# A change to a kernel

A Trainium2 kernel in Tile for eight cores. Each change is traced through the code before it is run; then its result is given, and at the end why.

## The inputs

From the reference program:

~~~python
kernel_name = 'mk_adaln_d1_jaxref_r4_b4c9d0'
~~~

The reference program's inputs, by name, type and shape, before any split over the cores:

~~~text
L0_attn_x: bfloat16 [1, 4096, 256]
L0_attn_Wq: bfloat16 [256, 256]
L0_attn_bq: bfloat16 [256]
L0_attn_Wk: bfloat16 [256, 256]
L0_attn_bk: bfloat16 [256]
L0_attn_Wv: bfloat16 [256, 256]
L0_attn_bv: bfloat16 [256]
L0_attn_Wo: bfloat16 [256, 256]
L0_attn_bo: bfloat16 [256]
L0_ffn_gate_w: bfloat16 [256, 8]
L0_ffn_gate_b: bfloat16 [8]
L0_ffn_W1: bfloat16 [8, 256, 1024]
L0_ffn_b1: bfloat16 [8, 1024]
L0_ffn_W2: bfloat16 [8, 1024, 256]
L0_ffn_b2: bfloat16 [8, 256]
L0_c: bfloat16 [1, 256]
L0_wmod: bfloat16 [256, 1536]
~~~

## The kernel

This version passes the check below. Parts that the changes do not touch are left out, as marked.

~~~python
import concourse.bass as bass
import concourse.tile as tile
from concourse import mybir
from concourse.kernels.custom_comms.mesh import (
    tile_mesh_allgather_device,
    tile_mesh_alltoall_device,
)
from concourse.masks import make_identity
F32 = mybir.dt.float32
BF = mybir.dt.bfloat16
OP = mybir.AluOpType
AF = mybir.ActivationFunctionType
GROUPS = [list(range(8))]
S, D, HD = 4096, 256, 16
NB = 8
E, FF = 8, 1024
BLK = [(0, 128), (1024, 128), (2048, 128), (3072, 64), (3584, 64)]
JOF = [next(j for j, (q0, T) in enumerate(BLK) if q0 <= 512 * b < q0 + 8 * T) for b in range(NB)]
PART = [(512 * b - BLK[JOF[b]][0]) // 512 for b in range(NB)]
END, MID, IDLE = "end", "mid", "idle"
LAST = 71
SHIFT = 0.25
def input_shard_spec():
    return {}
def recompute(tc, ins, out):
    nc = tc.nc
    x = ins["L0_attn_x"]
    NT = S // 128
    from contextlib import ExitStack
    kmn = "(k p) n -> p k n"
    with ExitStack() as es:
# ... lines 32 to 34 left out
        def bank(dt=F32):
            return ps.tile([128, 512 if dt == F32 else 1024], dt, name="bank", tag="bank", bufs=6)
        def row(src, n, name):
            t = c.tile([128, n], BF, name=name)
            nc.sync.dma_start(out=t[:], in_=src.to_broadcast([128, n]))
            return t
        wm = {}
        for n in ("Wq", "Wk", "Wv", "Wo"):
            wm[n] = c.tile([128, 2, D], BF, name="rc" + n)
            nc.sync.dma_start(out=wm[n][:], in_=ins["L0_attn_" + n].rearrange(kmn, p=128))
        bh = c.tile([16, 2, 16], BF, name="rcbh")
# ... lines 46 to 51 left out
        ident = c.tile([128, 128], BF, name="rcid")
        make_identity(nc, ident[:])
        mhalf = c.tile([128, 1], F32, name="rcmh")
        nc.vector.memset(mhalf[:], -0.5)
        pidx = c.tile([128, 1], mybir.dt.int32, name="rcpi")
        nc.gpsimd.iota(pidx[:], pattern=[[0, 1]], base=0, channel_multiplier=1)
        pf = c.tile([128, 1], F32, name="rcpf")
        nc.vector.tensor_copy(pf[:], pidx[:])
        mod = c.tile([128, 6, D], F32, name="rcmod")
        with tc.sbuf_pool(name="rc_m", bufs=1) as m:
            cc = m.tile([128, 2], BF, name="rccc")
            nc.sync.dma_start(out=cc[:], in_=ins["L0_c"][0, :].rearrange("(k p) -> p k", p=128))
            wmod = m.tile([128, 2, 1536], BF, name="rcwm")
            nc.sync.dma_start(out=wmod[:], in_=ins["L0_wmod"].rearrange(kmn, p=128))
            th = m.tile([128, 2], F32, name="rcth")
            nc.scalar.activation(th[:], cc[:], AF.Tanh, scale=0.5)
            nc.vector.tensor_scalar(th[:], th[:], 0.5, 0.5, OP.mult, OP.add)
            sc = m.tile([128, 2], BF, name="rcsc")
            nc.vector.tensor_tensor(sc[:], th[:], cc[:], OP.mult)
            scb = m.tile([128, 2, 128], BF, name="rcsb")
            nc.vector.tensor_copy(scb[:], sc[:].unsqueeze(2).to_broadcast([128, 2, 128]))
            for i in range(3):
                mp = bank()
                for k in range(2):
                    nc.tensor.matmul(mp[:], scb[:, k], wmod[:, k, 512 * i:512 * i + 512], start=(k == 0), stop=(k == 1))
                nc.vector.tensor_copy(mod[:, 2 * i:2 * i + 2].rearrange("p a d -> p (a d)"), mp[:])
            for i in (1, 4):
                nc.vector.tensor_scalar(mod[:, i], mod[:, i], 1.0, None, OP.add)
            for i in (2, 5):
                sgn = m.tile([128, D], F32, name=f"rcsg{i}")
                nc.vector.tensor_scalar(sgn[:], mod[:, i], 0.0, 2.0, OP.is_ge, OP.mult)
                nc.vector.tensor_scalar(sgn[:], sgn[:], -1.0, None, OP.add)
                ab = m.tile([128, D], F32, name=f"rcab{i}")
                nc.vector.tensor_tensor(ab[:], mod[:, i], sgn[:], OP.mult)
                nc.vector.scalar_tensor_tensor(mod[:, i], ab[:], 0.25, sgn[:], OP.max, OP.mult)
        def normalise(xin, scale, shift):
            st = w.tile([128, 6], F32, name="rcst")
            nc.vector.bn_stats(st[:], xin)
            mv = w.tile([128, 2], F32, name="rcmv")
            nc.vector.bn_aggr(mv[:], st[:])
            ve = w.tile([128, 1], F32, name="rcve")
            nc.vector.tensor_scalar(ve[:], mv[:, 1:2], 1e-5, None, OP.add)
            rs = w.tile([128, 1], F32, name="rcrs")
            nc.gpsimd.tensor_tensor(rs[:], ve[:], mhalf[:], OP.pow)
            h = w.tile([128, D], F32, name="rch")
            nc.vector.tensor_scalar(h[:], xin, mv[:, 0:1], rs[:], OP.subtract, OP.mult)
            nc.vector.tensor_tensor(h[:], h[:], mod[:, scale], OP.mult)
            hb = w.tile([128, D], BF, name="rchb")
            nc.vector.tensor_tensor(hb[:], h[:], mod[:, shift], OP.add)
            return hb
        def flip(src, dst):
            tp = bank(BF)
            for k in range(2):
                nc.tensor.transpose(tp[:, 128 * k:128 * k + 128], src[:, 128 * k:128 * k + 128], ident[:])
            nc.vector.tensor_copy(dst, tp[:, 0:256].rearrange("p (k t) -> p k t", k=2))
        attn = c.tile([128, NT, D], BF, name="rcat")
        with tc.sbuf_pool(name="rc_a", bufs=1) as a:
            hT = a.tile([128, 2, S], BF, name="rchT")
            v = a.tile([128, NT, D], BF, name="rcv")
            with tc.For_i(0, NT, 1) as t:
                xt = w.tile([128, D], BF, name="rcx")
                nc.sync.dma_start(out=xt[:], in_=x[0, bass.ds(t * 128, 128), :])
                hb = normalise(xt[:], 1, 0)
                hl = w.tile([128, 2, 128], BF, name="rchl")
# ... lines 116 to 120 left out
                vb = w.tile([128, D], BF, name="rcvb")
                nc.vector.tensor_tensor(vb[:], vp[:, 0:D], bv[:], OP.add)
                nc.vector.tensor_copy(v[:, bass.ds(t, 1), :], vb[:].unsqueeze(1))
            ki = a.tile([128, S], mybir.dt.int32, name="rcki")
            nc.gpsimd.iota(ki[:], pattern=[[1, S]], base=-128, channel_multiplier=0)
            kf = a.tile([128, S], F32, name="rckf")
            nc.vector.tensor_copy(kf[:], ki[:])
            qkT = [a.tile([16, S], BF, name=f"rcqk{i}") for i in range(2)]
            qrow = a.tile([128, 1], F32, name="rcqr")
            sm = a.tile([128, S], F32, name="rcsm")
            with tc.For_i(0, 16, 1) as h:
                wh = w.tile([128, 2, 2, 16], BF, name="rcwh")
                for i, n in enumerate(("Wq", "Wk")):
                    nc.vector.tensor_copy(wh[:, i], wm[n][:, :, bass.ds(h * 16, 16)])
                vh = w.tile([128, NT, 16], BF, name="rcvh")
                nc.vector.tensor_copy(vh[:], v[:, :, bass.ds(h * 16, 16)])
                bc = w.tile([16, 2, 1], F32, name="rcbc")
# ... lines 138 to 145 left out
                with tc.For_i(0, NT, 1) as t:
                    ql = w.tile([16, 128], BF, name="rcql")
# ... lines 148 to 154 left out
                    mx = w.tile([128, 1], F32, name="rcmx")
                    nc.vector.tensor_reduce(mx[:], sm[:], mybir.AxisListType.X, OP.max)
                    nc.vector.tensor_scalar(mx[:], mx[:], -0.25, None, OP.mult)
                    p = w.tile([128, S], BF, name="rcpp")
                    dn = w.tile([128, 1], F32, name="rcdn")
                    nc.scalar.activation(p[:], sm[:], AF.Exp, scale=0.25, bias=mx[:], accum_out=dn[:])
                    pT = w.tile([128, NT, 128], BF, name="rcpT")
# ... lines 162 to 169 left out
                    rd = w.tile([128, 1], F32, name="rcrd")
                    nc.vector.reciprocal(rd[:], dn[:])
                    nc.vector.tensor_scalar(attn[:, bass.ds(t, 1), bass.ds(h * 16, 16)], op_[:, 0:16].unsqueeze(1), rd[:], None, OP.mult)
        with tc.sbuf_pool(name="rc_f", bufs=1) as f:
            w1 = f.tile([128, E, 2, FF], BF, name="rcw1")
            w2 = f.tile([128, E, 8, D], BF, name="rcw2")
# ... lines 176 to 178 left out
            gw = f.tile([128, 2, E], BF, name="rcgw")
            nc.sync.dma_start(out=gw[:], in_=ins["L0_ffn_gate_w"].rearrange(kmn, p=128))
            b1r = f.tile([64, 128], BF, name="rcb1r")
            nc.sync.dma_start(out=b1r[:], in_=ins["L0_ffn_b1"].rearrange("e (f p) -> (e f) p", p=128))
            b2 = f.tile([128, E, D], BF, name="rcb2")
# ... lines 184 to 187 left out
            b1 = f.tile([128, 64], F32, name="rcb1")
            nc.vector.tensor_copy(b1[:], bp[:, 0:64])
            ii = f.tile([128, E], mybir.dt.int32, name="rcii")
            nc.gpsimd.iota(ii[:], pattern=[[1, E]], base=0, channel_multiplier=0)
            iof = f.tile([128, E], F32, name="rcio")
            nc.vector.tensor_copy(iof[:], ii[:])
            with tc.For_i(0, NT, 1) as t:
                xt = w.tile([128, D], BF, name="rcx")
                nc.sync.dma_start(out=xt[:], in_=x[0, bass.ds(t * 128, 128), :])
                al = w.tile([128, D], BF, name="rcal")
                nc.vector.tensor_copy(al[:].unsqueeze(1), attn[:, bass.ds(t, 1), :])
                aT = w.tile([128, 2, 128], BF, name="rcaT")
# ... lines 200 to 203 left out
                x2 = w.tile([128, D], F32, name="rcx2")
# ... lines 205 to 208 left out
                hl = w.tile([128, 2, 128], BF, name="rchl")
# ... lines 210 to 213 left out
                gs = w.tile([128, E], F32, name="rcgs")
                nc.vector.tensor_tensor(gs[:], gp[:, 0:E], gb_[:], OP.add)
                m8 = w.tile([128, 8], F32, name="rcm8")
                nc.vector.max(m8[:], gs[:])
                i8 = w.tile([128, 8], mybir.dt.uint32, name="rci8")
                nc.vector.max_index(i8[:], m8[:], gs[:])
                i8f = w.tile([128, 2], F32, name="rci8f")
                nc.vector.tensor_copy(i8f[:], i8[:, 0:2])
                ex = w.tile([128, 1], F32, name="rcex")
                nc.vector.tensor_tensor(ex[:], m8[:, 1:2], m8[:, 0:1], OP.subtract)
                nc.scalar.activation(ex[:], ex[:], AF.Exp)
                pr = w.tile([128, 2], F32, name="rcpr")
# ... lines 226 to 228 left out
                co = [w.tile([128, E], F32, name=f"rcco{i}") for i in range(2)]
# ... lines 230 to 232 left out
                acc = w.tile([128, D], F32, name="rcacc")
                nc.vector.memset(acc[:], 0.0)
                for e in range(E):
                    hr = w.tile([128, 8, 128], BF, name="rchr", bufs=2)
# ... lines 237 to 244 left out
                    y = w.tile([128, D], F32, name="rcy")
# ... lines 246 to 248 left out
                x3 = w.tile([128, D], BF, name="rcx3")
                nc.vector.tensor_tensor(x3[:], acc[:], x2[:], OP.add)
                nc.sync.dma_start(out=out[0, bass.ds(t * 128, 128), :], in_=x3[:])
def kernel(tc: tile.TileContext, ins: dict, outs: list) -> None:
    bad = fast(tc, ins, outs)
    with tc.If(bad > 0):
        recompute(tc, ins, outs[0])
def fast(tc, ins, outs):
# ... lines 257 to 261 left out
    with ExitStack() as es:
        cst = es.enter_context(tc.sbuf_pool(name="cst", bufs=1))
        wrk = es.enter_context(tc.sbuf_pool(name="wrk", bufs=2))
        ppool = es.enter_context(tc.sbuf_pool(name="ppool", bufs=6))
        post = es.enter_context(tc.sbuf_pool(name="post", bufs=2))
# ... lines 267 to 269 left out
        xt = [cst.tile([128, 4, D], BF, name=f"xt{b}") for b in range(2)]
        xsh = cst.tile([128, 3, D], BF, name="xsh")
        def load_x(b):
            nc.sync.dma_start(out=xt[b][:], in_=x[0, b * 512:(b + 1) * 512, :].rearrange("(t p) d -> p t d", p=128))
        warm = cst.tile([128, 1], F32, name="warm")
        nc.vector.memset(warm[:], 0.0)
        bq_col = cst.tile([128, 1], BF, name="bq_col")
        nc.vector.memset(bq_col[:], 0.0)
        load_x(0)
        wqkv = cst.tile([128, 3, 2, 32], BF, name="wqkv")
        for i, n in enumerate(("Wq", "Wk", "Wv")):
            nc.sync.dma_start(out=wqkv[:, i], in_=ins["L0_attn_" + n][:, bass.ds(pid * 32, 32)].rearrange("(k p) n -> p k n", p=128))
        c_col = cst.tile([128, 2], BF, name="c_col")
# ... lines 283 to 286 left out
        wmod = cst.tile([128, 2, 1536], BF, name="wmod")
        wmr = ins["L0_wmod"].rearrange("(k p) n -> p k n", p=128)
        nc.sync.dma_start(out=wmod[:, :, 0:512], in_=wmr[:, :, 0:512])
        nc.sync.dma_start(out=xsh[:], in_=x[0, bass.ds(pid * 384 + 1024, 384), :].rearrange("(t p) d -> p t d", p=128))
        nc.sync.dma_start(out=wmod[:, :, 512:1536], in_=wmr[:, :, 512:1536])
        wo = cst.tile([128, 2, D], BF, name="wo")
        nc.sync.dma_start(out=wo[:], in_=ins["L0_attn_Wo"].rearrange("(k p) n -> p k n", p=128))
        bv_col = cst.tile([128, 2], BF, name="bv_col")
        nc.sync.dma_start(out=bv_col[:], in_=ins["L0_attn_bv"].rearrange("(k p) -> p k", p=128))
        bo_bc = cst.tile([128, D], BF, name="bo_bc")
        nc.sync.dma_start(out=bo_bc[:], in_=ins["L0_attn_bo"].rearrange("(o n) -> o n", o=1).to_broadcast([128, D]))
        xown = cst.tile([128, len(BLK), D], BF, name="xown")
        for j, (q0, T) in enumerate(BLK):
            if T == 64:
                nc.gpsimd.memset(xown[64:128, j], 0.0)
        for j, (q0, T) in enumerate(BLK):
            nc.sync.dma_start(out=xown[0:T, j], in_=x[0, bass.ds(pid * T + q0, T), :])
        gw = cst.tile([128, 2, E], BF, name="gw")
        nc.sync.dma_start(out=gw[:], in_=ins["L0_ffn_gate_w"].rearrange("(k p) n -> p k n", p=128))
        gb_bc = cst.tile([128, E], BF, name="gb_bc")
        nc.sync.dma_start(out=gb_bc[:], in_=ins["L0_ffn_gate_b"].rearrange("(o n) -> o n", o=1).to_broadcast([128, E]))
        b1r = cst.tile([64, 128], BF, name="b1r")
        nc.sync.dma_start(out=b1r[:], in_=ins["L0_ffn_b1"].rearrange("e (f p) -> (e f) p", p=128))
        b2 = cst.tile([E, D], BF, name="b2")
        nc.sync.dma_start(out=b2[:], in_=ins["L0_ffn_b2"][:, :])
        w2o = post.tile([128, 8, D], BF, name="w2o", tag="ev", bufs=2)
        nc.sync.dma_start(out=w2o[:], in_=ins["L0_ffn_W2"][bass.ds(pid, 1)].rearrange("o (f p) n -> p (o f) n", p=128))
        b1o = cst.tile([128, 8], BF, name="b1o")
        nc.sync.dma_start(out=b1o[:], in_=ins["L0_ffn_b1"][bass.ds(pid, 1)].rearrange("o (f p) -> p (o f)", p=128))
        w1 = [cst.tile([128, 2, FF], BF, name=f"w1_{e}") for e in range(E)]
        w2 = [cst.tile([128, 8, D], BF, name=f"w2_{e}") for e in range(E)]
# ... lines 318 to 321 left out
        def load_expert(after):
            if expert_loads:
                a, src = expert_loads.pop(0)
                nc.gpsimd.tensor_copy(a[0:1, 0, 0:1], after)
                nc.sync.dma_start(out=a[:], in_=src)
        rid = cst.tile([128, 1], mybir.dt.int32, name="rid")
        nc.gpsimd.iota(rid[:], pattern=[[0, 1]], base=0, channel_multiplier=1)
        sel = cst.tile([128, 2, 2, 2, 16], BF, name="sel")
        wqk = cst.tile([128, 2, 2, 2, 2, 16], BF, name="wqk")
        nc.vector.memset(wqk[:], 0.0)
        nc.vector.memset(sel[:], 0.0)
        ident = cst.tile([128, 128], BF, name="ident")
        make_identity(nc, ident[:])
        zeros = cst.tile([128, 512], BF, name="zeros")
        nc.vector.memset(zeros[:], 0.0)
        mhalf = cst.tile([128, 4], F32, name="mhalf")
        nc.gpsimd.memset(mhalf[:], -0.5)
        vaug = cst.tile([128, 32, 2, 17], BF, name="vaug")
        nc.gpsimd.memset(vaug[:, :, :, 16:17], 1.0)
        b2p = cst.tile([128, D], BF, name="b2p")
        nc.gpsimd.memset(b2p[:], 0.0)
        recs, cTs = [], []
        for j, (q0, T) in enumerate(BLK):
            recs.append(post.tile([128, 8, 32], BF, name=f"rec{j}", bufs=1))
            cTs.append(post.tile([128, 128], BF, name=f"cT{j}", bufs=1))
            nc.gpsimd.memset(cTs[j][:], 0.0)
            if T == 64:
                nc.gpsimd.memset(recs[j][64:128], 0.0)
        def mod_cols(mps, vs):
            for vi, v in enumerate(vs):
                for ch in range(2):
                    col = 2 * vi + ch
                    for k in range(2):
                        nc.tensor.matmul(mps[:, col:col + 1], wmod[:, k, 256 * v + 128 * ch:256 * v + 128 * ch + 128],
                                         sc_c[:, k:k + 1], start=(k == 0), stop=(k == 1))
            mcol = cst.tile([128, 2, 2], F32, name=f"mcol{vs[0]}")
            nc.scalar.activation(mcol[:, 0], mps[:, 0:2], AF.Copy)
            nc.scalar.activation(mcol[:, 1], mps[:, 2:4], AF.Copy, bias=1.0)
            return mcol[:, 0], mcol[:, 1]
        pst = {}
        gates = []
        def post_setup():
            sc_b = cst.tile([128, 2, 128], BF, name="sc_b")
            nc.gpsimd.tensor_copy(sc_b[:], sc_c[:].unsqueeze(2).to_broadcast([128, 2, 128]))
            mps = bank([128, 512], F32, "mps")
            pst["sb"], pst["cb"] = mod_cols(mps, (3, 4))
            yield
            for gi, v in enumerate((2, 5)):
                gps = bank([128, 512], F32, "gps")
                for k in range(2):
                    nc.tensor.matmul(gps[:, 0:D], sc_b[:, k, :], wmod[:, k, 256 * v:256 * v + 256],
                                     start=(k == 0), stop=(k == 1))
                graw = cst.tile([128, D], F32, name=f"graw{gi}", tag="graw")
                nc.vector.tensor_copy(graw[:], gps[:, 0:D])
                sgn = cst.tile([128, D], F32, name=f"sgn{gi}", tag="sgn")
                nc.vector.tensor_scalar(sgn[:], graw[:], 0.0, 2.0, OP.is_ge, OP.mult)
                nc.vector.tensor_scalar(sgn[:], sgn[:], -1.0, None, OP.add)
                nc.vector.tensor_tensor(graw[:], graw[:], sgn[:], OP.mult)
                g_ = cst.tile([128, D], F32, name=f"g{gi}")
                nc.vector.scalar_tensor_tensor(g_[:], graw[:], 0.25, sgn[:], OP.max, OP.mult)
                gates.append(g_)
                yield
            ga = gates[0]
            bvb = cst.tile([128, 2, 128], BF, name="bvb")
            nc.gpsimd.tensor_copy(bvb[:], bv_col[:].unsqueeze(2).to_broadcast([128, 2, 128]))
            bps = bank([128, 512], F32, "bps")
            for k in range(2):
                nc.tensor.matmul(bps[:, 0:D], bvb[:, k, :], wo[:, k, :], start=(k == 0), stop=(k == 1))
            boe = cst.tile([128, D], F32, name="boe")
            nc.vector.tensor_tensor(boe[:], bps[:, 0:D], bo_bc[:], OP.add)
            nc.vector.tensor_tensor(boe[:], boe[:], ga[:], OP.mult)
            wog = cst.tile([128, 2, D], BF, name="wog")
            for k in range(2):
                nc.vector.tensor_tensor(wog[:, k], wo[:, k], ga[:], OP.mult)
            xr = cst.tile([128, len(BLK), D], F32, name="xr")
            for j in range(len(BLK)):
                nc.gpsimd.tensor_tensor(xr[:, j], xown[:, j], boe[:], OP.add)
            yield
            b1ps = bank([128, 64], BF, "b1ps")
            nc.tensor.transpose(b1ps, b1r[:], ident[0:64, 0:64])
            nb1 = cst.tile([128, 64], BF, name="nb1")
            nc.vector.tensor_scalar(nb1[:], b1ps, -1.0, None, OP.mult)
            pst["wog"], pst["xr"], pst["nb1"] = wog, xr, nb1
            yield
        now = {"cyc": 0, "prev": None, "mid": False, "cleared": False}
        def bank(shape, dt, name):
            if now["mid"]:
                n = 2 if dt == F32 else 4
                t = ps_s.tile([128, n * 512], dt, name="sp")[:]
            else:
                n = 1 if dt == F32 else 2
                t = ps_m.tile([128, n * 512], dt, name="mm", tag="mm")[:]
            cols = 1
            for d in shape[1:]:
                cols *= d
            t = t[0:shape[0], 0:cols]
            return t if len(shape) == 2 else t.rearrange("p (a b) -> p a b", a=shape[1])
        X = ps_x.tile([128, 512], F32, name="X")
        XO = X[:, 0:136].rearrange("p (a c) -> p a c", c=17)
        U, W = {}, {}
        hTs = cst.tile([128, 8, 2, 384], BF, name="hTs")
        def g_ln(xin, n, hT):
            mv = wrk.tile([128, 4, 2], F32, name="mv", bufs=3)
            for t in range(n):
                st = wrk.tile([128, 6], F32, name="st", bufs=4)
                nc.vector.bn_stats(st[:], xin[:, t, :])
                nc.vector.bn_aggr(mv[:, t, :], st[:])
                if n == 3 and t == 1:
                    yield
            ve = wrk.tile([128, 4], F32, name="ve", bufs=3)
            nc.vector.tensor_scalar(ve[:, 0:n], mv[:, 0:n, 1], 1e-5, None, OP.add)
            rs = wrk.tile([128, 4], F32, name="rs", bufs=3)
            nc.gpsimd.tensor_tensor(rs[:, 0:n], ve[:, 0:n], mhalf[:, 0:n], OP.pow)
            yield
            hh = []
            for t in range(n):
                h_ = wrk.tile([128, D], BF, name="hh", bufs=8)
# ... lines 439 to 441 left out
            tp = ps_m.tile([128, 2, 4, 128], BF, name="tp", tag="mm") if n == 4 else ps_s.tile([128, 2, 8, 128], BF, name="sp")[:, :, 0:4]
# ... lines 443 to 449 left out
        def g_ln_act(xin, n, hT):
            scr = wrk.tile([128, D], BF, name="scr", bufs=1)
            sm = wrk.tile([128, 4], F32, name="sm", bufs=1)
            for t in range(n):
                nc.scalar.activation(scr[:], xin[:, t, :], AF.Copy, accum_out=sm[:, t:t + 1])
            nm = wrk.tile([128, 4], F32, name="nm", bufs=1)
            nc.gpsimd.tensor_scalar(nm[:], sm[:], -1.0 / D, 0.0, OP.mult, OP.add)
            sq = wrk.tile([128, 4], F32, name="sq", bufs=1)
            for t in range(n):
                nc.scalar.activation(scr[:], xin[:, t, :], AF.Square, bias=nm[:, t:t + 1], accum_out=sq[:, t:t + 1])
            ve = wrk.tile([128, 4], F32, name="ve", bufs=3)
            nc.gpsimd.tensor_scalar(ve[:], sq[:], 1.0 / D, 1e-5, OP.mult, OP.add)
            rs = wrk.tile([128, 4], F32, name="rs", bufs=3)
            nc.gpsimd.tensor_tensor(rs[:], ve[:], mhalf[:], OP.pow)
            nb = wrk.tile([128, 4], F32, name="nb", bufs=1)
            nc.gpsimd.tensor_tensor(nb[:], nm[:], rs[:], OP.mult)
            hh = []
            for t in range(n):
                h_ = wrk.tile([128, D], BF, name="hh", bufs=8)
                nc.scalar.activation(h_[:], xin[:, t, :], AF.Identity, scale=rs[:, t:t + 1], bias=nb[:, t:t + 1])
                hh.append(h_)
            yield
            tp = ps_m.tile([128, 2, 4, 128], BF, name="tp", tag="mm")
# ... lines 473 to 478 left out
        def g_share():
            hO = cst.tile([128, 2, 384], BF, name="hO")
            yield from g_ln(xsh, 3, [hO[:, k] for k in range(2)])
            tile_mesh_allgather_device(tc, hTs[:].rearrange("p r k f -> p r (k f)"), hO[:].rearrange("p k f -> p (k f)"),
                                       "R p f -> S p R f", replica_groups=GROUPS, stream="h")
        def g_qkv(b):
            if b < 2:
                hTl = wrk.tile([128, 2, 512], BF, name="hT")
# ... lines 487 to 494 left out
            def project_v():
                vp = ps_m.tile([128, 4, 32], F32, name="vp", tag="mm")
                for t in range(4):
                    for k in range(2):
                        nc.tensor.matmul(vp[:, t, :], hT(k, 128 * t, 128 * t + 128), wqkv[:, 2, k, :],
                                         start=(k == 0), stop=(k == 1))
                nc.vector.tensor_copy(vaug[:, 4 * b:4 * b + 4, :, 0:16], vp[:].rearrange("p t (h i) -> p t h i", h=2))
            def project_qk():
                qk = ps_s.tile([128, 2, 512], F32, name="sp")
# ... lines 504 to 506 left out
                qt_ = wrk.tile([128, 512], F32, name="qt_")
                u = cst.tile([128, 512], BF, name=f"QK{b}")
                w = cst.tile([128, 512], BF, name=f"KQ{b}")
# ... lines 510 to 524 left out
        den = cst.tile([128, NB, 8], F32, name="den")
        def kslice(g, j):
            return (U if g >= 2 else W)[j // 4][32 * g:32 * g + 32, 128 * (j % 4):128 * (j % 4) + 128]
        def groups(b):
            gs = [(512, [(0, j, 0, 4, j == 4 * b + 1)]) for j in range(4 * b + 2)]
            if b < NB - 1:
                gs.append((512, [(0, 4 * b + 2, 1, 3, True), (384, 4 * b + 4, 3, 1, True)]))
            else:
                gs.append((384, [(0, 4 * b + 2, 1, 3, True)]))
            gs.append((256, [(0, 4 * b + 3, 2, 2, True)]))
            return gs
        def scores(b, grp, par):
            width, segs = grp
            sp = ps_s.tile([128, 2, 512], F32, name="sp")
            for (c0, j, q0, nq, _) in segs:
                for h in range(2):
                    g = h + 2 * par
                    nc.tensor.matmul(sp[:, h, c0:c0 + 128 * nq], kslice(g, j),
                                     (W if g >= 2 else U)[b][32 * g:32 * g + 32, 128 * q0:128 * (q0 + nq)], start=True, stop=True)
            return sp
        def expo(grp, sp):
            width, segs = grp
            p = ppool.tile([128, 2, 512], BF, name="p")
            nc.scalar.activation(p[:, :, 0:width], sp[:, :, 0:width], AF.Exp, scale=0.25)
            for (c0, j, q0, nq, masked) in segs:
                if masked:
                    nc.gpsimd.affine_select(p[:, :, c0:c0 + 128], p[:, :, c0:c0 + 128],
                                            pattern=[[0, 2], [1, 128]], compare_op=OP.is_ge,
                                            fill=0.0, base=0, channel_multiplier=-1)
            return p
        def pv(grp, p):
            for (c0, j, q0, nq, _) in grp[1]:
                for t in range(nq):
                    for h in range(2):
                        nc.tensor.matmul(XO[:, 2 * (q0 + t) + h, :], p[:, h, c0 + 128 * t:c0 + 128 * t + 128],
                                         vaug[:, j, h, :], start=False, stop=False, skip_group_check=True)
        def finish(b):
            oraw = wrk.tile([128, 8, 17], F32, name="oraw")
# ... lines 563 to 566 left out
            rden = wrk.tile([128, 8], F32, name="rden")
            nc.vector.reciprocal(rden[:], den[:, b, :])
            j, part = JOF[b], PART[b]
            T = BLK[j][1]
            if T == 128:
                if part == 0:
                    sends[j] = post.tile([128, 8, 32], BF, name=f"send{j}", bufs=1)
# ... lines 574 to 576 left out
            else:
                sends[j] = post.tile([64, 8, 32], BF, name=f"send{j}", bufs=1)
# ... lines 579 to 590 left out
        def g_after(j):
            T = BLK[j][1]
# ... lines 593 to 597 left out
            aT = post.tile([128, 2, 128], BF, name="aT")
# ... lines 599 to 605 left out
                nc.tensor.matmul(wp[:, 0:D], aT[:, k, :], pst["wog"][:, k, :], start=(k == 0), stop=(k == 1))
            x2 = post.tile([128, D], F32, name=f"x2_{j}", bufs=1)
            nc.vector.tensor_tensor(x2[:], wp[:, 0:D], pst["xr"][:, j], OP.add)
            st = post.tile([128, 6], F32, name="pst")
            nc.vector.bn_stats(st[:], x2[:])
            mv = post.tile([128, 2], F32, name="pmv")
            nc.vector.bn_aggr(mv[:], st[:])
            ve = post.tile([128, 1], F32, name="pve")
            nc.vector.tensor_scalar(ve[:], mv[:, 1:2], 1e-5, None, OP.add)
            rs = post.tile([128, 1], F32, name="prs")
            nc.gpsimd.tensor_tensor(rs[:], ve[:], mhalf[:, 0:1], OP.pow)
            h2 = post.tile([128, D], BF, name="h2")
            nc.vector.tensor_scalar(h2[:], x2[:], mv[:, 0:1], rs[:], OP.subtract, OP.mult)
            yield MID
            yield IDLE
            tp = bank([128, 2, 128], BF, "tp2")
            ts = [tp, tp]
            if tail["on"]:
                ts[1] = bank([128, 2, 128], BF, "tp2")
            for k in range(2):
                nc.tensor.transpose(ts[k][:, k, :], h2[:, 128 * k:128 * k + 128], ident[:])
            h2T = post.tile([128, 2, 128], BF, name=f"h2T{j}", bufs=1)
            for k in range(2):
                if tail["on"] and k:
                    nc.scalar.activation(h2T[:, k, :], ts[k][:, k, :], AF.Identity, scale=pst["cb"][:, k:k + 1], bias=pst["sb"][:, k:k + 1])
                    continue
                nc.vector.tensor_scalar(h2T[:, k, :], tp[:, k, :], pst["cb"][:, k:k + 1], pst["sb"][:, k:k + 1], OP.mult, OP.add)
            st_[j]["x2"], st_[j]["h2T"] = x2, h2T
            yield MID
            ffn.append(Moe(j))
            gp = bank([128, 512], F32, "gp")
            for k in range(2):
                nc.tensor.matmul(gp[:, 0:E], h2T[:, k, :], gw[:, k, :], start=(k == 0), stop=(k == 1))
            gs = post.tile([128, E], F32, name="gs")
            nc.vector.tensor_tensor(gs[:], gp[:, 0:E], gb_bc[:], OP.add)
            m8 = post.tile([128, 8], F32, name="m8")
            i8 = post.tile([128, 8], mybir.dt.uint32, name="i8")
            nc.vector.max(m8[:], gs[:])
            nc.vector.max_index(i8[:], m8[:], gs[:])
            i8f = post.tile([128, 2], F32, name="i8f")
            nc.vector.tensor_copy(i8f[:], i8[:, 0:2])
            dm = post.tile([128, 1], F32, name="dm")
            nc.vector.tensor_tensor(dm[:], m8[:, 1:2], m8[:, 0:1], OP.subtract)
            ex = post.tile([128, 1], F32, name="ex")
            nc.scalar.activation(ex[:], dm[:], AF.Exp)
            pr = post.tile([128, 2], F32, name="pr")
            nc.vector.tensor_scalar(pr[:, 1:2], ex[:], 1.0, None, OP.add)
            nc.vector.reciprocal(pr[:, 0:1], pr[:, 1:2])
            nc.vector.tensor_tensor(pr[:, 1:2], ex[:], pr[:, 0:1], OP.mult)
            cc = post.tile([128, E], F32, name="cc")
            c2 = post.tile([128, E], F32, name="c2")
            nc.vector.tensor_scalar(c2[:], iota8[:], i8f[:, 1:2], pr[:, 1:2], OP.is_equal, OP.mult)
            nc.vector.tensor_scalar(cc[:], iota8[:], i8f[:, 0:1], pr[:, 0:1], OP.is_equal, OP.mult)
            comb = post.tile([128, E], BF, name="comb")
# ... lines 660 to 662 left out
            combB = post.tile([128, E, T], BF, name=f"combB{j}", bufs=1)
            for e0 in range(0, E, 4):
                cps = bank([128, 4, 128], F32, "cb")
                for e in range(4):
                    nc.tensor.matmul(cps[:, e, :], comb[:, e0 + e:e0 + e + 1].to_broadcast([128, 128]), ident[:], start=True, stop=True)
                if tail["on"]:
                    nc.scalar.activation(combB[:, e0:e0 + 4], cps[:, :, 0:T], AF.Copy)
                else:
                    nc.vector.tensor_copy(combB[:, e0:e0 + 4], cps[:, :, 0:T])
                st_[j]["combB"], st_[j]["experts"] = combB, e0 + 4
                yield END if e0 == 0 else MID
            cps = bank([128, 128], BF, "cp")
            nc.tensor.transpose(cps[0:E, :], comb[:], ident[:])
            cT = cTs[j]
            nc.vector.tensor_copy(cT[0:E, :], cps[0:E, :])
            st_[j]["cT"] = cT
            yield
        def g_b2p():
# ... lines 681 to 684 left out
            bO = post.tile([128, 2], BF, name="bO", bufs=1)
            nc.vector.tensor_copy(bO[:], bp[:, 0:2])
            bT = post.tile([128, E, 2], BF, name="bT", bufs=1)
# ... lines 688 to 693 left out
            for d in range(2):
                nc.tensor.transpose(bq_[0:E, 128 * d:128 * d + 128], bT[:, :, d], ident[:])
            nc.vector.tensor_tensor(b2p[0:E, :], bq_[0:E, :], b2[:], OP.add)
            yield
        ffn = []
        tail = {"on": False, "n": 0}
        class Moe:
            def __init__(self, j):
                self.j, self.T = j, BLK[j][1]
                self.nf = 512 // self.T
                self.Y = X[:, 256:512] if self.T == 128 else X[:, 256 + 128 * (j % 2):384 + 128 * (j % 2)]
                self.h2T = st_[j]["h2T"]
                self.todo = [(e, f0) for e in range(E) for f0 in range(0, 8, self.nf)]
                self.wait, self.pend = [], []
            def up(self, slot=False, force=False):
                if not self.todo or (len(self.wait) > 2 and not force):
                    return False
                T, nf = self.T, self.nf
                e, f0 = self.todo.pop(0)
                if slot:
                    hp = ps_s.tile([128, 2, 512], F32, name="sp")[:, 0].rearrange("p (f t) -> p f t", t=T)
                else:
                    hp = ps_m.tile([128, nf, T], F32, name="hp", tag="mm")[:]
                for f in range(nf):
                    for k in range(2):
                        nc.tensor.matmul(hp[:, f, :], w1[e][:, k, 128 * (f0 + f):128 * (f0 + f) + 128], self.h2T[:, k, 0:T],
                                         start=(k == 0), stop=(k == 1))
                hm = post.tile([128, nf, T], BF, name="hm", tag="hm", bufs=9)
                nc.vector.tensor_tensor(hm[:], hp, pst["nb1"][:, 8 * e + f0:8 * e + f0 + nf].unsqueeze(2).to_broadcast([128, nf, T]), OP.max)
                self.wait.append((e, f0, hm))
                self.weigh()
                return True
            def weigh(self):
                s_ = st_[self.j]
                while self.wait and self.wait[0][0] < s_.get("experts", 0):
                    e, f0, hm = self.wait.pop(0)
                    hs = post.tile([128, self.nf, self.T], BF, name="hs", tag="hs", bufs=5)
                    tail["n"] += 1
                    eng = nc.vector if tail["on"] and tail["n"] % 2 else nc.gpsimd
                    eng.tensor_tensor(hs[:], hm[:], s_["combB"][:, e:e + 1, :].to_broadcast([128, self.nf, self.T]), OP.mult)
                    self.pend.append((e, f0, hs))
            def down(self, least=3):
                self.weigh()
                if len(self.pend) < (least if self.todo or self.wait else 1):
                    return False
                T, Y = self.T, self.Y
                e, f0, hs = self.pend.pop(0)
                for f in range(self.nf):
                    ff = f0 + f
                    if T == 128:
                        nc.tensor.matmul(Y, hs[:, f, :], w2[e][:, ff, :], start=False, stop=False, skip_group_check=True)
                    else:
                        for d in range(2):
                            nc.tensor.matmul(Y[:, T * d:T * d + T], w2[e][:, ff, 128 * d:128 * d + 128], hs[:, f, :],
                                             start=False, stop=False, skip_group_check=True)
                return True
            def end(self):
                if self.todo or self.wait or self.pend or "cT" not in st_[self.j]:
                    return False
                j, T, Y = self.j, self.T, self.Y
                x2, cT = st_[j]["x2"], cTs[j]
                if T == 128:
                    nc.tensor.matmul(Y, cT[:], b2p[:], start=False, stop=False, skip_group_check=True)
                else:
                    for d in range(2):
                        nc.tensor.matmul(Y[:, T * d:T * d + T], b2p[:, 128 * d:128 * d + 128], cT[:, 0:T],
                                         start=False, stop=False, skip_group_check=True)
                x3 = post.tile([T, D], BF, name=f"x3_{j}", bufs=1)
                t_ = post.tile([T, D], F32, name="fin")
                if T == 128:
                    nc.vector.tensor_tensor(t_[:], Y, gates[1][:], OP.mult)
                else:
                    yT = post.tile([128, 2, T], BF, name="yT")
                    nc.vector.tensor_copy(yT[:], Y.rearrange("p (d t) -> p d t", d=2))
                    yp = ps_m.tile([T, D], BF, name="cp", tag="mm")
                    for d in range(2):
                        nc.tensor.transpose(yp[:, 128 * d:128 * d + 128], yT[:, d, :], ident[:])
                    nc.vector.tensor_tensor(t_[:], yp[:], gates[1][0:T], OP.mult)
                if j + 1 < len(BLK) and T == 128:
                    nc.vector.memset(Y, 0.0)
                nc.vector.tensor_tensor(x3[:], t_[:], x2[0:T], OP.add)
                ev = post.tile([T, 8, D], BF, name=f"ev{j}", tag="ev", bufs=2)
                tile_mesh_allgather_device(tc, ev[:], x3[:], "R p f -> S p R f", replica_groups=GROUPS, stream="out")
                q0 = BLK[j][0]
                nc.sync.dma_start(out=out[0, q0:q0 + 8 * T, :].rearrange("(r p) d -> p r d", p=T), in_=ev[:])
                ffn.pop(0)
                return True
        iota8i = cst.tile([128, E], mybir.dt.int32, name="iota8i")
        nc.gpsimd.iota(iota8i[:], pattern=[[1, E]], base=0, channel_multiplier=0)
        iota8 = cst.tile([128, E], F32, name="iota8")
        nc.vector.tensor_copy(iota8[:], iota8i[:])
        def step(lst):
            pos = MID if now["mid"] else END
            while lst:
                g = lst[0]
                if want.get(g, pos) != pos:
                    return False
                try:
                    r = next(g)
# ... lines 793 to 795 left out
                if r in (END, MID):
                    want[g] = r
                elif r is None:
                    want.pop(g, None)
                return r is not IDLE
            return False
        want = {}
        qkv = [g_qkv(b) for b in range(NB)]
# ... lines 804 to 809 left out
        waiting = []
        def cycle(b, ga, gb, after_scores=None):
            cyc, prev = now["cyc"], now["prev"]
            sa_ = scores(b, ga, 0)
# ... lines 814 to 824 left out
            cleared = now["cleared"]
            now["cleared"] = False
            if prev and not cleared:
                pv(prev[1], prev[2])
            work = bool(ffn) and cyc < LAST
            if work:
                ffn[0].up()
            now["mid"] = True
            projected = cyc > 2 and step(qq)
            if not projected and not (cyc > 3 and step(low)) and not step(chains) and work and len(ffn) > 1:
                if not ffn[0].up(slot=True):
                    ffn[1].up(slot=True)
            now["mid"] = False
            if prev and cleared:
                pv(prev[1], prev[2])
            if work and ffn:
                ffn[0].down()
            if prev:
                pv(prev[3], prev[4])
            if prev and prev[0] != b:
                pb_ = prev[0]
                finish(pb_)
                now["cleared"] = True
                if 64 * (PART[pb_] + 1) == BLK[JOF[pb_]][1]:
                    waiting.append((cyc + 3, g_after(JOF[pb_])))
            elif work and ffn:
                ffn[0].end()
            if not projected:
                (cyc > 1 and step(qq)) or (cyc > 3 and step(low)) or step(chains)
            now["prev"] = (b, ga, pa, gb, pb)
            now["cyc"] += 1
        def cycles(b):
            gs = groups(b)
            return [(b, gs[ci], gs[ci + 1]) for ci in range(0, len(gs), 2)]
        def rest_of_start():
            next(qkv[1])
            next(sh)
            for g in (sh, qkv[1]):
                for _ in g:
                    pass
        with tc.manual_schedule(engines={mybir.EngineType.PE, mybir.EngineType.DVE}):
            nc.tensor.matmul(X[:], zeros[:, 0:128], zeros[:], start=True, stop=False, skip_group_check=True)
            next(qkv[0])
            th = cst.tile([128, 2], F32, name="th")
            nc.scalar.activation(th[:], c_col[:], AF.Tanh, scale=0.5)
            sg = cst.tile([128, 2], F32, name="sg")
            nc.vector.tensor_scalar(sg[:], th[:], 0.5, 0.5, OP.mult, OP.add)
            sc_c = cst.tile([128, 2], BF, name="sc_c")
            nc.vector.tensor_tensor(sc_c[:], sg[:], c_col[:], OP.mult)
            mps = ps_m.tile([128, 512], F32, name="mm", tag="mm")
            sa, ca = mod_cols(mps, (0, 1))
            rb = cst.tile([128, 1], mybir.dt.int32, name="rb")
            nc.vector.tensor_scalar(rb[:], rid[:], 80, None, OP.bitwise_and)
            rbf = cst.tile([128, 1], F32, name="rbf")
            nc.vector.tensor_copy(rbf[:], rb[:])
            n1 = cst.tile([128, 1], F32, name="n1")
            nc.vector.tensor_scalar(n1[:], rbf[:], 16.0, None, OP.is_equal)
            not1 = cst.tile([128, 1], F32, name="not1")
            nc.vector.tensor_scalar(not1[:], n1[:], -1.0, 1.0, OP.mult, OP.add)
            ksh = cst.tile([128, 1], F32, name="ksh")
# ... lines 885 to 893 left out
            bqp = ps_m.tile([128, 512], F32, name="mm", tag="mm")
            nc.tensor.matmul(bqp[:, 0:1], sel[:].rearrange("p a h s i -> p (a h s i)"), bq_col[:], start=True, stop=True)
            b1q = cst.tile([128, 1], F32, name="b1q")
            nc.vector.tensor_tensor(b1q[:], bqp[:, 0:1], ksh[:], OP.add)
            t1 = cst.tile([128, 1], F32, name="t1")
# ... lines 899 to 907 left out
        with tc.manual_schedule(engines={mybir.EngineType.PE}):
# ... lines 909 to 917 left out
            lo = post.tile([128, NB * 8], F32, name="lo", bufs=1)
            dn = den[:].rearrange("p b c -> p (b c)")
            nc.vector.tensor_scalar(lo[:], dn, 1e-26, None, OP.is_ge)
            ok = post.tile([128, NB * 8], F32, name="ok", bufs=1)
            nc.vector.scalar_tensor_tensor(ok[:], dn, 1e30, lo[:], OP.is_le, OP.mult)
            okm = post.tile([128, 1], F32, name="okm", bufs=1)
            nc.vector.tensor_reduce(okm[:], ok[:], mybir.AxisListType.X, OP.min)
            okb = post.tile([128, 2], BF, name="okb", bufs=1)
            nc.vector.tensor_scalar(okb[:], okm[:].to_broadcast([128, 2]), 0.0, None, OP.is_equal)
            oka = post.tile([128, 8, 2], BF, name="oka", bufs=1)
            tile_mesh_allgather_device(tc, oka[:], okb[:], "R p f -> S p R f", replica_groups=GROUPS, stream="flag")
            tail["on"] = True
            def ffn_step(slot):
                if not ffn:
                    return False
                m = ffn[0]
                a_ = m.up(slot=slot, force=True)
                b_ = m.down(least=2)
                return a_ or b_ or m.end()
            def warm_pe(n):
                wt = ps_s.tile([128, 2, 512], F32, name="sp")
                for i in range(n):
                    nc.tensor.matmul(wt[:, 0], zeros[:, 0:128], zeros[:], start=True, stop=True)
            i = 0
            def slot():
                return i % 4 > 0
            want.clear()
            while chains or (ffn and len(ffn[0].todo) > 0):
                step(chains)
                ffn_step(slot())
                i += 1
            warm_pe(2)
            last = g_after(len(BLK) - 1)
            now["mid"] = True
            def last_step():
                with tc.high_priority():
                    next(last, None)
            def fill(n):
                nonlocal i
                for _ in range(n):
                    i += 1
                    if not ffn_step(slot()):
                        warm_pe(3)
            last_step()
            fill(1)
            last_step()
            while ffn:
                fill(1)
            fill(1)
            last_step()
            last_step()
            last_step()
            last_step()
            def up(n):
                nonlocal i
                for _ in range(n):
                    i += 1
                    ffn[0].up(slot=i % 2, force=True)
            up(6)
            last_step()
            up(1)
            last_step()
            up(1)
            last_step()
            for _ in last:
                pass
            ffn[0].down()
            ffn[0].down()
            onec = post.tile([128, 1], BF, name="onec", bufs=1)
            nc.gpsimd.memset(onec[:], 1.0)
            fp = ps_m.tile([128, 512], F32, name="mm", tag="mm")
            nc.tensor.matmul(fp[0:1, 0:16], onec[:], oka[:].rearrange("p r f -> p (r f)"), start=True, stop=True)
            fs = post.tile([1, 1], F32, name="fs", bufs=1)
            nc.vector.tensor_reduce(fs[:], fp[0:1, 0:16], mybir.AxisListType.X, OP.add)
            fi = post.tile([1, 1], mybir.dt.int32, name="fi", bufs=1)
            nc.vector.tensor_copy(fi[:], fs[:])
            while ffn:
                i += 1
                ffn_step(i % 2)
            return nc.values_load(fi[0:1, 0:1], min_val=0, max_val=2048)
~~~

## The check

Each version is built for the chip and then run in the instruction-level simulator with its race detector on. The run must end, and the outputs must be finite and agree with the reference within bounds. A version can fail by a data race, a semaphore race, a deadlock, NaN or inf, wrong values, a read of memory that it has not written, or a refusal by the build. The simulator fills memory that was never written with NaN and refuses most reads of bytes that still belong to an earlier tile. Tile gives a tile its slot at its first write; tiles of one tag take their slots in the order in which the code first writes them, while other ready work may be reordered; a deadlock over slots is found when the kernel is built.

## Change 1, to the kernel above

~~~diff
--- before.py
+++ after.py
@@ -365,6 +365,19 @@
             nc.gpsimd.tensor_copy(sc_b[:], sc_c[:].unsqueeze(2).to_broadcast([128, 2, 128]))
             mps = bank([128, 512], F32, "mps")
             pst["sb"], pst["cb"] = mod_cols(mps, (3, 4))
+            for ch in range(2):
+                for k in range(2):
+                    nc.tensor.matmul(mps[:, 8 + ch:9 + ch], wmod[:, k, 1280 + 128 * ch:1408 + 128 * ch],
+                                     sc_c[:, k:k + 1], start=(k == 0), stop=(k == 1))
+            gcol = cst.tile([128, 2], F32, name="gcol")
+            nc.vector.tensor_copy(gcol[:], mps[:, 8:10])
+            gsg = cst.tile([128, 2], F32, name="gsg")
+            nc.vector.tensor_scalar(gsg[:], gcol[:], 0.0, 2.0, OP.is_ge, OP.mult)
+            nc.vector.tensor_scalar(gsg[:], gsg[:], -1.0, None, OP.add)
+            nc.vector.tensor_tensor(gcol[:], gcol[:], gsg[:], OP.mult)
+            nc.vector.tensor_scalar(gcol[:], gcol[:], 0.25, None, OP.max)
+            nc.vector.tensor_tensor(gcol[:], gcol[:], gsg[:], OP.mult)
+            pst["gcol"] = gcol
             yield
             for gi, v in enumerate((2, 5)):
                 gps = bank([128, 512], F32, "gps")
@@ -705,7 +718,7 @@
                 self.h2T = st_[j]["h2T"]
                 self.todo = [(e, f0) for e in range(E) for f0 in range(0, 8, self.nf)]
                 self.wait, self.pend = [], []
-            def up(self, slot=False, force=False):
+            def up(self, slot=False, force=False, act=False):
                 if not self.todo or (len(self.wait) > 2 and not force):
                     return False
                 T, nf = self.T, self.nf
@@ -719,7 +732,13 @@
                         nc.tensor.matmul(hp[:, f, :], w1[e][:, k, 128 * (f0 + f):128 * (f0 + f) + 128], self.h2T[:, k, 0:T],
                                          start=(k == 0), stop=(k == 1))
                 hm = post.tile([128, nf, T], BF, name="hm", tag="hm", bufs=9)
-                nc.vector.tensor_tensor(hm[:], hp, pst["nb1"][:, 8 * e + f0:8 * e + f0 + nf].unsqueeze(2).to_broadcast([128, nf, T]), OP.max)
+                nb = pst["nb1"][:, 8 * e + f0:8 * e + f0 + nf].unsqueeze(2).to_broadcast([128, nf, T])
+                if act:
+                    hr = post.tile([128, nf, T], BF, name="hr", tag="hs", bufs=5)
+                    nc.scalar.activation(hr[:], hp, AF.Copy)
+                    nc.gpsimd.tensor_tensor(hm[:], hr[:], nb, OP.max)
+                else:
+                    nc.vector.tensor_tensor(hm[:], hp, nb, OP.max)
                 self.wait.append((e, f0, hm))
                 self.weigh()
                 return True
@@ -729,7 +748,7 @@
                     e, f0, hm = self.wait.pop(0)
                     hs = post.tile([128, self.nf, self.T], BF, name="hs", tag="hs", bufs=5)
                     tail["n"] += 1
-                    eng = nc.vector if tail["on"] and tail["n"] % 2 else nc.gpsimd
+                    eng = nc.vector if tail["on"] and tail["n"] % 4 else nc.gpsimd
                     eng.tensor_tensor(hs[:], hm[:], s_["combB"][:, e:e + 1, :].to_broadcast([128, self.nf, self.T]), OP.mult)
                     self.pend.append((e, f0, hs))
             def down(self, least=3):
@@ -759,19 +778,19 @@
                         nc.tensor.matmul(Y[:, T * d:T * d + T], b2p[:, 128 * d:128 * d + 128], cT[:, 0:T],
                                          start=False, stop=False, skip_group_check=True)
                 x3 = post.tile([T, D], BF, name=f"x3_{j}", bufs=1)
-                t_ = post.tile([T, D], F32, name="fin")
                 if T == 128:
+                    t_ = post.tile([T, D], F32, name="fin")
                     nc.vector.tensor_tensor(t_[:], Y, gates[1][:], OP.mult)
                 else:
                     yT = post.tile([128, 2, T], BF, name="yT")
-                    nc.vector.tensor_copy(yT[:], Y.rearrange("p (d t) -> p d t", d=2))
+                    nc.vector.tensor_tensor(yT[:], Y.rearrange("p (d t) -> p d t", d=2),
+                                            pst["gcol"][:].unsqueeze(2).to_broadcast([128, 2, T]), OP.mult)
                     yp = ps_m.tile([T, D], BF, name="cp", tag="mm")
                     for d in range(2):
                         nc.tensor.transpose(yp[:, 128 * d:128 * d + 128], yT[:, d, :], ident[:])
-                    nc.vector.tensor_tensor(t_[:], yp[:], gates[1][0:T], OP.mult)
                 if j + 1 < len(BLK) and T == 128:
                     nc.vector.memset(Y, 0.0)
-                nc.vector.tensor_tensor(x3[:], t_[:], x2[0:T], OP.add)
+                nc.vector.tensor_tensor(x3[:], t_[:] if T == 128 else yp[:], x2[0:T], OP.add)
                 ev = post.tile([T, 8, D], BF, name=f"ev{j}", tag="ev", bufs=2)
                 tile_mesh_allgather_device(tc, ev[:], x3[:], "R p f -> S p R f", replica_groups=GROUPS, stream="out")
                 q0 = BLK[j][0]
@@ -968,12 +987,13 @@
             last_step()
             last_step()
             last_step()
-            def up(n):
+            def up(n, act=False):
                 nonlocal i
                 for _ in range(n):
                     i += 1
-                    ffn[0].up(slot=i % 2, force=True)
-            up(6)
+                    ffn[0].up(slot=i % 2, force=True, act=act)
+            up(3, act=True)
+            up(3)
             last_step()
             up(1)
             last_step()
~~~

### Trace

1. Hunks in order.
 - `post_setup`: four matmuls into `mps` columns 8 and 9, new `cst` tiles `gcol` and `gsg` ([128,2] F32), six DVE instructions, `pst["gcol"]`.
 - `up`: an `act` flag. When set, ACT copies `hp` to a new tile `hr` (tag "hs", 5 slots) and GpSimd takes the max into `hm`.
 - `weigh`: the DVE/GpSimd split moves from `% 2` to `% 4`.
 - `end`: for T == 64, `yT` is now Y times `gcol`, and `x3` reads the PSUM tile `yp` directly. `t_` exists only for T == 128.
 - Tail: `up(6)` becomes `up(3, act=True)` and `up(3)`.

2. Columns of `mps`. `bank([128, 512], F32, "mps")` returns 512 columns whether the tile comes from `ps_s` or `ps_m`. `mod_cols` writes 0 to 3, so 8 and 9 are inside the tile and unused. The weight slices are 1280:1408 for ch=0 and 1408:1536 for ch=1, and `wmod` has 1536 columns. 256*5 = 1280 is the base that the gate loop uses for v=5. Shapes are [128,128] stationary and [128,1] moving, giving [128,1].

3. Accumulation flags. Could `start=True` on column 9 spoil column 8? The Trainium skill's page on PSUM says that a first matmul clears bits over the whole bank on the written quadrants, but not the data. Column 8 has finished with k=1 before column 9 starts, and columns 0 to 3 finished earlier. No open group loses its partial sum.

4. Bank conflict in `mps`. ACT reads columns 0:4 in `mod_cols` while PE is due to write 8:10 of the same bank. Tile tracks same-bank pairs of two engines within a tensor, so the PE write waits for ACT. Under manual PE order, can this stall for ever? The two ACT reads need only the eight earlier PE matmuls, which precede the new four, so the wait ends. The DVE copy reads only columns 8:10, both written.

5. Value of `gcol`. `gsg` = 2*(g>=0) - 1. `gcol` becomes g*gsg = |g|, then max with 0.25, then times the sign. That is the formula of `g_`, with the modulation column on partitions instead of rows. All six instructions are in DVE program order on tracked tiles; Tile adds the same-engine waits that a read-after-write needs. `pst["gcol"]` is set before the first yield of `post_setup`; `pst["nb1"]`, which every `up` reads, is set later in the same generator, so any Moe that reaches `end` finds the key.

6. `yT` in `end`. For T=64, Y is [128, 128], laid out as (d t) with the feature 128*d + p on partition p; the down matmul writes `Y[:, T * d:T * d + T]` from `w2[e][:, ff, 128 * d:...]`. Broadcasting `gcol` as [128,2,64] therefore multiplies feature 128*d+p by `gcol[p,d]`. This agrees with `gates[1]` on the transposed side. One input is PSUM, the other SBUF. Rounding to bf16 now falls after the gate, with the same relative size.

7. `x3` from `yp`. `t_[:] if T == 128 else yp[:]` evaluates only the chosen arm, so the undefined name is never met. `yp` is [64,256] bf16 in PSUM, fully written by two transposes of 128 columns; `x2[0:T]` is SBUF. DVE may read bf16 from PSUM, and only one input is PSUM. For j=3 and 4 the memset of Y is skipped by `T == 128`. For T == 128 the path through `t_` keeps its order.

8. `hr` operands. For j=4, T=64 and nf=8, so `hp` is [128,8,64] in one bank, either as the `ps_s` half or a `ps_m` tile. ACT reads PSUM F32 and writes bf16 to SBUF. GpSimd then reads `hr` and `nb`, both SBUF, and writes SBUF `hm`; no PSUM operand reaches GpSimd. The innermost broadcast of `nb` resembles the existing GpSimd copy into `sc_b`. Rounding before a max against a bf16 value gives the same number as rounding after it, since rounding is monotone.

9. Does tag "hs" deadlock? `while ffn: fill(1)` has emptied the list, so all earlier `hs` tiles have their down matmuls earlier in PE order. Moe(4) has `todo` of 8 entries. Lines 660 to 662 are left out, so whether `up` precedes the first `combB` part is open; both cases follow.
 - `combB` not yet made: hr0, hr1, hr2, then hs0, hs1 take five slots; hs2, hs3, hs4 reuse the slots of hr0 to hr2 once the GpSimd max has read them. hs5 needs a down.
 - Four experts ready: hr0, hs0, hr1, hs1, hr2 fill five; hs2 takes a slot of a read `hr`. No `hr` waits for a down of this Moe.

10. Could a blocked `hs` hold up the down that frees it? Down k reads only hs k. The PE instructions before the first down are the up matmuls, the `combB` matmuls and the `cps` transpose; none reads an `hs`. hs0 never waits for a later down, so down 0 can run, then hs5, and so on to hs7. DVE is not under manual schedule in this part (`engines={mybir.EngineType.PE}`), so an `hs` without a slot need not precede the `cT` copy or `hm` writes in the DVE stream.

11. Tag "hm" has 9 slots for 8 tiles of Moe(4). First writes must run hm0 to hm2 (GpSimd), then hm3 onwards (DVE). hm0 to hm2 need only `hr`, which needs PE and an `hs` slot free by step 9. PSUM slots of `hp` are released by the ACT read for the first three and by DVE after; PE's next `up` therefore waits on an instruction that depends only on earlier PE work.

12. The `% 4` split changes only the engine. DVE and GpSimd both take all-SBUF operands starting at partition 0. `hr` has the same shape and dtype as `hs` for j=4, so the slot does not grow; `gcol` and `gsg` add a few dozen bytes per partition.

13. Weighing: no step produced a fault. The riskiest new access is `hr` sharing the five "hs" slots; it closes because only `up(3, act=True)` makes `hr` tiles and each is released by `nc.gpsimd.tensor_tensor(hm[:], hr[:], nb, OP.max)`, not by a down. The second risk, the gate moved to columns, closes on the (d t) layout. What remains open is the left-out part of `g_after` and the builder's scheduling. The forecast is that the version passes.

Verdict before the run: it passes the check (chance of passing: 87 in 100).

### Result

The version was refused by the build.

~~~text
AssertionError: tensor_tensor on nc.gpsimd: max with in0 dt.bfloat16, in1 dt.bfloat16 and out dt.bfloat16 has no Pool-engine datapath: with a floating-point out the Pool engine runs only pow, or add, subtract and mult on floating-point inputs (neuron-cc: NCC_IBIR766 "the Pool engine only supports pow/add/subtract/mult for float TensorTensor", or NCC_IXCG966 / NCC_IXCG083 when in0 is a 32- or 64-bit integer); use nc.vector.tensor_tensor
~~~

## Trying a fix

The message refuses a `tensor_tensor` with `max` on `nc.gpsimd` whose in0, in1 and out are all bfloat16. The change adds one such call, in the `act` arm of `up`: `nc.gpsimd.tensor_tensor(hm[:], hr[:], nb, OP.max)`. `hr` and `hm` are `BF` tiles, and `nb` is a view of the `BF` tile `nb1`. By the message, `tensor_tensor` with a floating-point out on the Pool engine runs only pow, or add, subtract and mult on floating-point inputs. Step 8 checked memories and shapes, not the operation. The repair can supply an engine that has max for this `tensor_tensor`. VectorE already takes this max in the other arm. Moving only this line keeps the ScalarE evacuation of `hp`, the tile `hr` and the early release of the PSUM slot. The other printed `nc.gpsimd.tensor_tensor` calls use pow, add or mult, and `eng.tensor_tensor` uses mult, so none repeats the slip.

~~~diff
--- before.py
+++ after.py
@@ -737,5 +737,5 @@
                     hr = post.tile([128, nf, T], BF, name="hr", tag="hs", bufs=5)
                     nc.scalar.activation(hr[:], hp, AF.Copy)
-                    nc.gpsimd.tensor_tensor(hm[:], hr[:], nb, OP.max)
+                    nc.vector.tensor_tensor(hm[:], hr[:], nb, OP.max)
                 else:
                     nc.vector.tensor_tensor(hm[:], hp, nb, OP.max)
~~~

VectorE has the max, and both inputs are in SBUF and start at partition 0. Each `hr` needs only the up matmuls and a slot of tag "hs", and its release needs only this max, so the five slots still turn over. The new risk is that VectorE now carries both the release of `hr` and most `hs` writes, in an order the builder picks. A later refusal, for instance over `yp` or `gcol`, could also have been hidden. Both seem unlikely. Chance of passing: 86 in 100.

The patched version passed the check.

The run confirms that the type and operation of that one line were the whole refusal, and that `gcol`, `yp` and the slots of `hr` pass with it; the patched version was not run on a chip. The patch cures the fault for the check. It gives up moving three maxima off VectorE, which now reads `hr` instead of `hp`. Dropping `hr` and reading `hp` directly would also be legal, but would take back the ScalarE copy.

## Why change 1 failed

The deciding rule comes from the message: the Pool engine runs only some operations of `tensor_tensor` when the output is floating-point, and max is not among them. Before the change this max stood on `nc.vector`, which protected it. The call is met at `up(3, act=True)`, while the kernel is being built.

On a chip. The build refuses this version, so no program exists and nothing reaches a chip.

The trace in hindsight. Step 8 went wrong. It closed the GpSimd instruction with "no PSUM operand reaches GpSimd" and a comparison of the broadcast with the copy into `sc_b`. Memory, shape and rounding were checked; whether Pool has a floating-point max was assumed.

The printed code gave a hint. Each printed `nc.gpsimd.tensor_tensor` that was there before the change uses `OP.pow`, `OP.add` or `OP.mult`, while the line being replaced had its max on `nc.vector`. That is no proof, but it showed that this operation was new to the engine and needed its own rule. Step 12's engine swap remains legal, since `weigh` uses `OP.mult`.

Step 13 named the "hs" slots as the riskiest access. The patched version keeps `hr` in those slots and passes, so the sharing itself was sound; the release now comes from VectorE. Steps 9, 11 and 13 took the GpSimd max as an instruction that can run, and that part of them fell with step 8. Step 13's forecast of a pass failed for the same reason.

To carry over. When a change moves an elementwise `tensor_tensor` to GpSimd, check the ALU operation together with the dtypes, besides the memory of the operands: by the message, a floating-point output there allows only pow, or add, subtract and mult on floating-point inputs.
